# The geometric-algebra sign table behind the first layer's weights, in a two-layer group-norm, Clifford-linear and binary-conv kernel

A Trainium2 kernel in raw Bass, reviewed for correctness before it was run.

## The reference

~~~python
import numpy as np
import jax
import jax.numpy as jnp
def _softmax(x, axis=-1):
    return jax.nn.softmax(x, axis=axis)
def _gelu(x):
    return jax.nn.gelu(x, approximate=True)
def _silu(x):
    return jax.nn.silu(x)
def _sigmoid(x):
    return jax.nn.sigmoid(x)
def _layernorm(x, axis=-1, eps=1e-5):
    m = jnp.mean(x, axis=axis, keepdims=True)
    v = jnp.var(x, axis=axis, keepdims=True)
    return (x - m) / jnp.sqrt(v + eps)
def _scatter_add(tgt, idx, src, axis=0):
    return tgt.at[idx].add(src)
def _segment_sum(src, seg, n):
    return jax.ops.segment_sum(src, seg, n)
kernel_name = 'mk_conv_preact_d2_conv_nchw512_25efb1'
def setup_inputs(seed: int = 0):
    np.random.seed(seed)
    _w = jnp.asarray
    def _rec_inputs():
        import jax
        import jax.numpy as jnp
        _gk = jax.random.key(seed)
        x = -0.0001546 + 1 * jax.random.normal(jax.random.fold_in(_gk, 1), (2048, 512, 8, 8), jnp.float32)
        return x
    x = _rec_inputs()
    def _L0_conv_setup():
        import jax, jax.numpy as jnp
        import numpy as np
        _TERMS = [(0, 0, 0, 1), (0, 1, 1, 1), (0, 2, 2, 1), (0, 3, 3, 1), (0, 4, 4, -1), (0, 5, 5, -1), (0, 6, 6, -1), (0, 7, 7, -1), (1, 0, 1, 1), (1, 1, 0, 1), (1, 2, 4, -1), (1, 3, 5, 1), (1, 4, 2, 1), (1, 5, 3, -1), (1, 6, 7, -1), (1, 7, 6, -1), (2, 0, 2, 1), (2, 1, 4, 1), (2, 2, 0, 1), (2, 3, 6, -1), (2, 4, 1, -1), (2, 5, 7, 1), (2, 6, 3, 1), (2, 7, 5, -1), (3, 0, 3, 1), (3, 1, 5, -1), (3, 2, 6, 1), (3, 3, 0, 1), (3, 4, 7, -1), (3, 5, 1, -1), (3, 6, 2, -1), (3, 7, 4, 1), (4, 0, 4, 1), (4, 1, 2, 1), (4, 2, 1, -1), (4, 3, 7, 1), (4, 4, 0, 1), (4, 5, 6, -1), (4, 6, 5, 1), (4, 7, 3, -1), (5, 0, 5, 1), (5, 1, 3, -1), (5, 2, 7, 1), (5, 3, 1, 1), (5, 4, 6, 1), (5, 5, 0, 1), (5, 6, 4, -1), (5, 7, 2, -1), (6, 0, 6, 1), (6, 1, 7, -1), (6, 2, 3, -1), (6, 3, 2, 1), (6, 4, 5, -1), (6, 5, 4, 1), (6, 6, 0, 1), (6, 7, 1, 1), (7, 0, 7, 1), (7, 1, 6, 1), (7, 2, 5, -1), (7, 3, 4, 1), (7, 4, 3, 1), (7, 5, 2, -1), (7, 6, 1, 1), (7, 7, 0, 1)]
        def _clifford_table():
            T = np.zeros((8, 8, 8), dtype=np.float32)
            for k, p, q, s in _TERMS:
                T[k, p, q] = s
            return jnp.asarray(T)
        _T = _clifford_table()
        key = jax.random.key(seed)
        k1, k2 = jax.random.split(key)
        C_in, C_out = (8, 8)
        x = jax.random.normal(k1, (4096, 512, C_in, 8), dtype=jnp.float32)
        weight = jax.random.normal(k2, (C_out, C_in, 8), dtype=jnp.float32) * C_in ** (-0.5)
        bias = jnp.zeros((C_out, 8), dtype=jnp.float32)
        return {'x': x, 'weight': weight, 'bias': bias}
    _L0_conv_all = _L0_conv_setup()
    _L0_conv_in = {k: v for k, v in _L0_conv_all.items() if k in ('weight', 'bias', )}
    del _L0_conv_all
    def _L1_conv_setup():
        import jax, jax.numpy as jnp
        import numpy as np
        from jax import lax
        EPS = 1e-05
        GROUPS = 16
        def _batchnorm(x, gamma, beta):
            m = jnp.mean(x, axis=(0, 2, 3), keepdims=True)
            v = jnp.mean((x - m) ** 2, axis=(0, 2, 3), keepdims=True)
            xhat = (x - m) * lax.rsqrt(v + EPS)
            return xhat * gamma[None, :, None, None] + beta[None, :, None, None]
        @jax.custom_vjp
        def binary_act(x):
            return jnp.sign(x)
        def _ba_fwd(x):
            return (jnp.sign(x), x)
        def _ba_bwd(x, g):
            return (jnp.clip(2.0 - 2.0 * jnp.abs(x), a_min=0.0) * g,)
        binary_act.defvjp(_ba_fwd, _ba_bwd)
        @jax.custom_vjp
        def binary_weight(w):
            return jnp.sign(w)
        def _bw_fwd(w):
            return (jnp.sign(w), w)
        def _bw_bwd(w, g):
            mask = jnp.logical_or(w >= 1.0, w <= -1.0)
            return (jnp.where(mask, 0.0, g),)
        binary_weight.defvjp(_bw_fwd, _bw_bwd)
        def _weight_scale(w):
            co = w.shape[0]
            wf = w.reshape(co, -1)
            bw = wf - jnp.mean(wf, axis=-1, keepdims=True)
            std = jnp.std(wf - jnp.mean(wf, axis=-1, keepdims=True), axis=-1, ddof=1, keepdims=True)
            bw = bw / std
            sw = jnp.mean(jnp.abs(bw), axis=-1).reshape(co, 1, 1, 1)
            return lax.stop_gradient(sw)
        key = jax.random.key(seed)
        ks = jax.random.split(key, 7)
        N, C, H, W = (64, 512, 32, 32)
        k = 3
        x = jax.random.normal(ks[0], (N, C, H, W), dtype=jnp.float32)
        conv_w = jax.random.normal(ks[1], (C, C // GROUPS, k, k), dtype=jnp.float32) * 0.1
        bn1_gamma = jnp.ones((C,), jnp.float32)
        bn1_beta = jnp.zeros((C,), jnp.float32)
        bn2_gamma = jnp.ones((C,), jnp.float32)
        bn2_beta = jnp.zeros((C,), jnp.float32)
        prelu_a = jnp.full((C,), 0.25, jnp.float32)
        return {'x': x, 'conv_w': conv_w, 'bn1_gamma': bn1_gamma, 'bn1_beta': bn1_beta, 'bn2_gamma': bn2_gamma, 'bn2_beta': bn2_beta, 'prelu_a': prelu_a}
    _L1_conv_all = _L1_conv_setup()
    _L1_conv_in = {k: v for k, v in _L1_conv_all.items() if k in ('conv_w', 'bn1_gamma', 'bn1_beta', 'bn2_gamma', 'bn2_beta', 'prelu_a', )}
    del _L1_conv_all
    return {
        "x": x,
        "L0_conv_weight": _L0_conv_in["weight"],
        "L0_conv_bias": _L0_conv_in["bias"],
        "L1_conv_conv_w": _L1_conv_in["conv_w"],
        "L1_conv_bn1_gamma": _L1_conv_in["bn1_gamma"],
        "L1_conv_bn1_beta": _L1_conv_in["bn1_beta"],
        "L1_conv_bn2_gamma": _L1_conv_in["bn2_gamma"],
        "L1_conv_bn2_beta": _L1_conv_in["bn2_beta"],
        "L1_conv_prelu_a": _L1_conv_in["prelu_a"],
    }
def reference(x, L0_conv_weight, L0_conv_bias, L1_conv_conv_w, L1_conv_bn1_gamma, L1_conv_bn1_beta, L1_conv_bn2_gamma, L1_conv_bn2_beta, L1_conv_prelu_a):
    import jax
    import jax.numpy as jnp
    def _L0_conv_ref(x, weight, bias):
        import jax, jax.numpy as jnp
        import numpy as np
        _TERMS = [(0, 0, 0, 1), (0, 1, 1, 1), (0, 2, 2, 1), (0, 3, 3, 1), (0, 4, 4, -1), (0, 5, 5, -1), (0, 6, 6, -1), (0, 7, 7, -1), (1, 0, 1, 1), (1, 1, 0, 1), (1, 2, 4, -1), (1, 3, 5, 1), (1, 4, 2, 1), (1, 5, 3, -1), (1, 6, 7, -1), (1, 7, 6, -1), (2, 0, 2, 1), (2, 1, 4, 1), (2, 2, 0, 1), (2, 3, 6, -1), (2, 4, 1, -1), (2, 5, 7, 1), (2, 6, 3, 1), (2, 7, 5, -1), (3, 0, 3, 1), (3, 1, 5, -1), (3, 2, 6, 1), (3, 3, 0, 1), (3, 4, 7, -1), (3, 5, 1, -1), (3, 6, 2, -1), (3, 7, 4, 1), (4, 0, 4, 1), (4, 1, 2, 1), (4, 2, 1, -1), (4, 3, 7, 1), (4, 4, 0, 1), (4, 5, 6, -1), (4, 6, 5, 1), (4, 7, 3, -1), (5, 0, 5, 1), (5, 1, 3, -1), (5, 2, 7, 1), (5, 3, 1, 1), (5, 4, 6, 1), (5, 5, 0, 1), (5, 6, 4, -1), (5, 7, 2, -1), (6, 0, 6, 1), (6, 1, 7, -1), (6, 2, 3, -1), (6, 3, 2, 1), (6, 4, 5, -1), (6, 5, 4, 1), (6, 6, 0, 1), (6, 7, 1, 1), (7, 0, 7, 1), (7, 1, 6, 1), (7, 2, 5, -1), (7, 3, 4, 1), (7, 4, 3, 1), (7, 5, 2, -1), (7, 6, 1, 1), (7, 7, 0, 1)]
        def _clifford_table():
            T = np.zeros((8, 8, 8), dtype=np.float32)
            for k, p, q, s in _TERMS:
                T[k, p, q] = s
            return jnp.asarray(T)
        _T = _clifford_table()
        wT = jnp.einsum('kpq,oip->oikq', _T.astype(weight.dtype), weight)
        out = jnp.einsum('oikq,biq->bok', wT, x.reshape(-1, *x.shape[-2:]))
        out = out.reshape(*x.shape[:-2], *out.shape[-2:])
        return out + bias
    def _L1_conv_ref(x, conv_w, bn1_gamma, bn1_beta, bn2_gamma, bn2_beta, prelu_a):
        import jax, jax.numpy as jnp
        import numpy as np
        from jax import lax
        EPS = 1e-05
        GROUPS = 16
        def _batchnorm(x, gamma, beta):
            m = jnp.mean(x, axis=(0, 2, 3), keepdims=True)
            v = jnp.mean((x - m) ** 2, axis=(0, 2, 3), keepdims=True)
            xhat = (x - m) * lax.rsqrt(v + EPS)
            return xhat * gamma[None, :, None, None] + beta[None, :, None, None]
        @jax.custom_vjp
        def binary_act(x):
            return jnp.sign(x)
        def _ba_fwd(x):
            return (jnp.sign(x), x)
        def _ba_bwd(x, g):
            return (jnp.clip(2.0 - 2.0 * jnp.abs(x), a_min=0.0) * g,)
        binary_act.defvjp(_ba_fwd, _ba_bwd)
        @jax.custom_vjp
        def binary_weight(w):
            return jnp.sign(w)
        def _bw_fwd(w):
            return (jnp.sign(w), w)
        def _bw_bwd(w, g):
            mask = jnp.logical_or(w >= 1.0, w <= -1.0)
            return (jnp.where(mask, 0.0, g),)
        binary_weight.defvjp(_bw_fwd, _bw_bwd)
        def _weight_scale(w):
            co = w.shape[0]
            wf = w.reshape(co, -1)
            bw = wf - jnp.mean(wf, axis=-1, keepdims=True)
            std = jnp.std(wf - jnp.mean(wf, axis=-1, keepdims=True), axis=-1, ddof=1, keepdims=True)
            bw = bw / std
            sw = jnp.mean(jnp.abs(bw), axis=-1).reshape(co, 1, 1, 1)
            return lax.stop_gradient(sw)
        res = x
        h = _batchnorm(x, bn1_gamma, bn1_beta)
        h = binary_act(h)
        sw = _weight_scale(conv_w)
        bw = binary_weight(conv_w) * sw
        h = lax.conv_general_dilated(h, bw, window_strides=(1, 1), padding=((1, 1), (1, 1)), feature_group_count=GROUPS, dimension_numbers=('NCHW', 'OIHW', 'NCHW'))
        h = _batchnorm(h, bn2_gamma, bn2_beta)
        h = h + res
        a = prelu_a[None, :, None, None]
        return jnp.where(h > 0, h, a * h)
    def _gn(v, G=32, eps=1e-5):
        B_, C_, H_, W_ = v.shape
        g = v.reshape(B_, G, C_ // G, H_, W_)
        m = jnp.mean(g, axis=(2, 3, 4), keepdims=True)
        s = jnp.var(g, axis=(2, 3, 4), keepdims=True)
        return ((g - m) / jnp.sqrt(s + eps)).reshape(v.shape)
    def _ln_c(v, eps=1e-6):
        m = jnp.mean(v, axis=1, keepdims=True)
        s = jnp.var(v, axis=1, keepdims=True)
        return (v - m) / jnp.sqrt(s + eps)
    def _ln_t(v, eps=1e-5):
        m = jnp.mean(v, axis=-1, keepdims=True)
        s = jnp.var(v, axis=-1, keepdims=True)
        return (v - m) / jnp.sqrt(s + eps)
    def _to_tokens(v):
        B_, C_, H_, W_ = v.shape
        return v.reshape(B_, C_, H_ * W_).transpose(0, 2, 1)
    def _from_tokens(t, like):
        B_, C_, H_, W_ = like.shape
        return t.transpose(0, 2, 1).reshape(B_, C_, H_, W_)
    x = x + _L0_conv_ref(_gn(x), L0_conv_weight, L0_conv_bias)
    x = x + _L1_conv_ref(_gn(x), L1_conv_conv_w, L1_conv_bn1_gamma, L1_conv_bn1_beta, L1_conv_bn2_gamma, L1_conv_bn2_beta, L1_conv_prelu_a)
    return x
_drawn_inputs = setup_inputs
def setup_inputs(seed=0):
    import zlib
    import numpy as np
    out = dict(_drawn_inputs(seed))
    spreads = {'L0_conv_bias': (0.0, 0.1),
     'L1_conv_bn1_gamma': (1.0, 0.598),
     'L1_conv_bn1_beta': (0.0, 0.1),
     'L1_conv_bn2_gamma': (1.0, 0.2),
     'L1_conv_bn2_beta': (0.0, 0.407),
     'L1_conv_prelu_a': (0.25, 0.6)}
    factors = {}
    for name, (base, spread) in spreads.items():
        noise = np.random.default_rng([zlib.crc32(name.encode()), seed]).standard_normal(out[name].shape)
        drawn = base * np.exp(spread * noise) if base else spread * noise
        out[name] = jnp.asarray(drawn.astype(out[name].dtype))
    for name, factor in factors.items():
        out[name] = (out[name] * factor).astype(out[name].dtype)
    return out
~~~

## The kernel before

This version gave wrong values:

~~~text
output 0 (2048, 512, 8, 8): relative error 8.519e-01 (under 2e-2 is asked for); farthest at (1463, 209, 3, 5): 19.683988571166992 for -14.858534812927246
~~~

~~~python
from contextlib import ExitStack
import numpy as np
import concourse.bass as bass
from concourse import mybir
ALU = mybir.AluOpType
ACT = mybir.ActivationFunctionType
F32 = mybir.dt.float32
F16 = mybir.dt.float16
BF16 = mybir.dt.bfloat16
P = 128
C = 512
S = 64
SIDE = 8
J = C // P
NB = 8
FB = NB * J * S
BANK = 512
BANKS = FB // BANK
PER = NB // BANKS
NS = 3
NS2 = 4
EPS = 1e-5
ST = 6
TAPS = 9
PAD = SIDE + 2
CG = 32
UA, UB = 0, 1
def clifford_terms():
    order = [0, 1, 2, 4, 3, 5, 6, 7]
    table = np.zeros((8, 8, 8), np.float32)
    for p in range(8):
        for q in range(8):
            a, b = order[p], order[q]
            swaps = sum(bin((a >> n) & b).count("1") for n in range(1, 3))
            table[order.index(a ^ b), p, q] = -1.0 if swaps % 2 else 1.0
    return table
def two_layer_kernel(nc, x, w0, b0, conv_w, g1, be1, g2, be2, prelu_a, ident_in, gavg_in, clif_in, out):
    N = x.shape[0]
    B = N // NB
    assert B * NB == N and B > 4 and (B - 4) % NS == 0 and (B - 4) % NS2 == 0
    xb = x.rearrange("(b n) (q j) h w -> b q n (j h w)", n=NB, j=J)
    ob = out.rearrange("(b n) (q j) h w -> b q n (j h w)", n=NB, j=J)
    y_dram = nc.dram_tensor("y_scratch", [B, C, NB * S], F32).ap()
    h_dram = nc.dram_tensor("h_scratch", [B, C, NB * S], F16).ap()
    bn1_dram = nc.dram_tensor("bn1_scratch", [C, 2], F32).ap()
    bn2_dram = nc.dram_tensor("bn2_scratch", [C, 2], F32).ap()
    y_quad = y_dram.rearrange("b (q j) f -> b q (j f)", j=J)
    y_chan = y_dram.rearrange("b (k p) f -> b p k f", p=P)
    h_quad = h_dram.rearrange("b (q j) f -> b q (j f)", j=J)
    h_chan = h_dram.rearrange("b (k p) f -> b p k f", p=P)
    with ExitStack() as ctx:
        def sb(name, shape, dt=F32):
            return ctx.enter_context(nc.sbuf_tensor(name, shape, dt))
        def sem(name):
            return ctx.enter_context(nc.semaphore(name))
        ring_a = sb("ring_a", [P, NS, FB])
        ring_b = sb("ring_b", [P, NS, FB])
        ring_c = sb("ring_c", [P, NS, FB])
        ring_h = sb("ring_h", [P, NS2, FB], F16)
        gT = sb("gT", [P, BANKS, BANK])
        padded = sb("padded", [P, 2, J, NB * PAD * PAD], BF16)
        tuples = sb("tuples", [P, B * J * ST])
        y_tuples = tuples[:, :].rearrange("p (b j s) -> p b j s", j=J, s=ST)
        h_tuples = tuples[:, :].rearrange("p (b j s) -> p b j s", j=J, s=ST)
        gn1 = sb("gn1", [P, B, 2, NB])
        ident = sb("ident", [P, P])
        identb = sb("identb", [P, P], BF16)
        gavg = sb("gavg", [P, P])
        clif = sb("clif", [S, 8, P])
        w0_sb = sb("w0_sb", [S, 8])
        W0T = sb("W0T", [P, P])
        ones = sb("ones", [P, P], BF16)
        bias3 = sb("bias3", [P, BANK], BF16)
        brow = sb("brow", [1, 3, S])
        bpart = sb("bpart", [1, 3, S], BF16)
        cw = sb("cw", [P, J, CG * TAPS])
        cw_cent = sb("cw_cent", [P, J, CG * TAPS])
        cw_sign = sb("cw_sign", [P, J, TAPS, P], BF16)
        conv_wT = sb("conv_wT", [P, J, TAPS, P], BF16)
        wtup = sb("wtup", [P, J, ST])
        wagg = sb("wagg", [P, J, 2])
        wabs = sb("wabs", [P, J])
        wvar = sb("wvar", [P, J])
        wrstd = sb("wrstd", [P, J])
        scale_w = sb("scale_w", [P, J])
        minus_half = sb("minus_half", [P, NB])
        half = sb("half", [P, 1])
        gb1 = sb("gb1", [P, 2, J])
        gb2 = sb("gb2", [P, 2, J])
        slope = sb("slope", [P, 2, J])
        bagg = sb("bagg", [P, J, 2])
        btmp = sb("btmp", [P, 4, J])
        bn1_q = sb("bn1_q", [P, J, 2])
        bn1_c = sb("bn1_c", [P, J, 2])
        bn2_c = sb("bn2_c", [P, J, 2])
        bn2_q = sb("bn2_q", [P, J, 2])
        xs = sb("xs", [P, NB, ST])
        xdev = sb("xdev", [P, 3, NB * 2])
        xve = sb("xve", [P, NB])
        xr = sb("xr", [P, NB])
        xnm = sb("xnm", [P, NB])
        us = sb("us", [P, 2, NB // 2, ST])
        udev = sb("udev", [P, 2, 3, NB])
        uve = sb("uve", [P, 2, NB // 2])
        ur = sb("ur", [P, 2, NB // 2])
        unm = sb("unm", [P, 2, NB // 2])
        gnb = sb("gnb", [P, 2, NB])
        def psum(name, shape):
            return ctx.enter_context(nc.psum_tensor(name, shape, F32))
        psX = psum("psX", [P, BANKS, BANK])
        psT = psum("psT", [P, 2, BANK])
        psS = psum("psS", [P, BANK])
        psW = psum("psW", [P, BANK])
        h_bank = [psX[:, k, :] for k in range(BANKS)] + [psT[:, 0, :], psT[:, 1, :], psS[:, :], psW[:, :]]
        x_mean, x_var = psW[:, 0:8], psW[:, 8:16]
        u_mean = [psS[:, 16 + 8 * u:20 + 8 * u] for u in (UA, UB)]
        u_var = [psS[:, 20 + 8 * u:24 + 8 * u] for u in (UA, UB)]
        const_loaded = sem("const_loaded")
        cleared = sem("cleared")
        prep = sem("prep")
        w0_summed = sem("w0_summed")
        cw_signed = sem("cw_signed")
        cw_turned = sem("cw_turned")
        w_centred = sem("w_centred")
        w_abs_done = sem("w_abs_done")
        w_var_done = sem("w_var_done")
        w_rstd_done = sem("w_rstd_done")
        x_loaded = [sem(f"x_loaded{s}") for s in range(NS)]
        xstat_done = sem("xstat_done")
        xmean_done = sem("xmean_done")
        xdev_step = sem("xdev_step")
        xvar_done = sem("xvar_done")
        xve_done = sem("xve_done")
        xrstd_done = sem("xrstd_done")
        xnm_done = sem("xnm_done")
        g_done = sem("g_done")
        turned = sem("turned")
        gT_done = sem("gT_done")
        x1_done = sem("x1_done")
        ustat_done = sem("ustat_done")
        umean_done = sem("umean_done")
        udev_step = sem("udev_step")
        uvar_done = sem("uvar_done")
        uve_done = sem("uve_done")
        umean_kept = sem("umean_kept")
        urstd_done = sem("urstd_done")
        unm_done = sem("unm_done")
        y_done = sem("y_done")
        ychan_done = sem("ychan_done")
        y_stored = [sem(f"y_stored{s}") for s in range(NS)]
        bn1_step = sem("bn1_step")
        bn1_pow = sem("bn1_pow")
        bn1_ready = sem("bn1_ready")
        bn1_out = sem("bn1_out")
        bn1_in = sem("bn1_in")
        root_done = sem("root_done")
        y2_loaded = [sem(f"y2_loaded{s}") for s in range(NS2)]
        signed = sem("signed")
        conv_done = sem("conv_done")
        h_copied = sem("h_copied")
        h_counted = sem("h_counted")
        h_stored = [sem(f"h_stored{s}") for s in range(NS2)]
        bn2_step = sem("bn2_step")
        bn2_pow = sem("bn2_pow")
        bn2_ready = sem("bn2_ready")
        bn2_out = sem("bn2_out")
        bn2_in = sem("bn2_in")
        y3_loaded = [sem(f"y3_loaded{s}") for s in range(NS)]
        h3_loaded = [sem(f"h3_loaded{s}") for s in range(NS)]
        affine_done = sem("affine_done")
        v_done = sem("v_done")
        relu_done = sem("relu_done")
        gn_copied = sem("gn_copied")
        x1_rebuilt = sem("x1_rebuilt")
        z_done = sem("z_done")
        res_done = sem("res_done")
        out_stored = [sem(f"out_stored{s}") for s in range(NS)]
        def blocks(eng, body, slots):
            loops = (B - 4) // slots
            body(0, 0)
            body(0, 1)
            with eng.Fori(0, loops) as i:
                for c in range(2, 2 + slots):
                    body(i, c)
            body(loops, 2)
            body(loops, 3)
        def is_first(i, c, n=1):
            return isinstance(i, int) and i == 0 and c < n
        def is_last(i, c, slots, n=1):
            return isinstance(i, int) and slots * i + c >= B - n
        def row(ap, b):
            if isinstance(b, int):
                return ap[b]
            one = ap[bass.ds(b, 1)]
            return one.rearrange("a p f -> (a p) f") if len(one.shape) == 3 else one.rearrange(
                "a p n f -> (a p) n f")
        def by_sample(tile):
            return tile.rearrange("p (n f) -> p n f", n=NB)
        N_CONST = 12
        BN1_STEPS = J + 1
        block = ctx.enter_context(nc.Block())
        @block.sync
        def _(sp):
            sp.dma_start(by_sample(ring_a[:, 0, :]), xb[0]).then_inc(x_loaded[0], 16)
            for dst, src in ((gavg[:, :], gavg_in), (ident[:, :], ident_in), (clif[:, :, :], clif_in),
                             (brow[:, 0, :], b0.rearrange("(a o) k -> a (o k)", a=1)),
                             (gb1[:, 0, :], g1.rearrange("(q j) -> q j", j=J)),
                             (gb1[:, 1, :], be1.rearrange("(q j) -> q j", j=J)),
                             (slope[:, 0, :], prelu_a.rearrange("(q j) -> q j", j=J)),
                             (cw[:, :, :], conv_w.rearrange("(k p) i a b -> p k (i a b)", p=P)),
                             (gb2[:, 0, :], g2.rearrange("(k p) -> p k", p=P)),
                             (gb2[:, 1, :], be2.rearrange("(k p) -> p k", p=P)),
                             (w0_sb[:, :], w0.rearrange("o i p -> (i p) o"))):
                sp.dma_start(dst, src, allow_slow_non_contiguous=True).then_inc(const_loaded, 16)
            sp.dma_start(slope[:, 1, :], prelu_a.rearrange("(q j) -> q j", j=J)).then_inc(const_loaded, 16)
            sp.dma_start(by_sample(ring_a[:, 1, :]), xb[1]).then_inc(x_loaded[1], 16)
            def store_y(b, s):
                sp.wait_ge(y_done, 4 * b + 4)
                sp.dma_start(row(y_quad, b), ring_c[:, s, :]).then_inc(y_stored[s], 16)
            def pass1(i, c):
                b = NS * i + c
                ahead, before = (c + 2) % NS, (c - 1) % NS
                if not is_last(i, c, NS, 2):
                    if not is_first(i, c):
                        sp.wait_ge(x1_done, 4 * b)
                    sp.dma_start(by_sample(ring_a[:, ahead, :]), row(xb, b + 2)).then_inc(x_loaded[ahead], 16)
                if not is_first(i, c):
                    store_y(b - 1, before)
            blocks(sp, pass1, NS)
            store_y(B - 1, (B - 1) % NS)
            def y2_slot(s):
                return ring_a[:, s, :] if s < NS else ring_b[:, s - NS, :]
            for s in range(NS):
                sp.wait_ge(y_stored[s], 16 * ((B - 1 - s) // NS + 1))
            for s in range(2):
                sp.dma_start(y2_slot(s).rearrange("p (k f) -> p k f", k=J), y_chan[s]).then_inc(y2_loaded[s], 16)
            sp.wait_ge(bn1_ready, 1)
            sp.dma_start(bn1_dram.rearrange("(q j) s -> q (j s)", j=J),
                         bn1_q[:, :, :].rearrange("p j s -> p (j s)")).then_inc(bn1_out, 16)
            sp.wait_ge(bn1_out, 16)
            sp.dma_start(bn1_c[:, :, :], bn1_dram.rearrange("(k p) s -> p k s", p=P),
                         allow_slow_non_contiguous=True).then_inc(bn1_in, 16)
            def store_h(b, s):
                sp.wait_ge(h_copied, 4 * b + 4)
                sp.dma_start(row(h_chan, b), ring_h[:, s, :].rearrange("p (k f) -> p k f", k=J)).then_inc(
                    h_stored[s], 16)
            def pass2(i, c):
                b = NS2 * i + c
                ahead, before = (c + 2) % NS2, (c - 1) % NS2
                if not is_last(i, c, NS2, 2):
                    if not is_first(i, c, 2):
                        sp.wait_ge(signed, 4 * b - 4)
                    sp.dma_start(y2_slot(ahead).rearrange("p (k f) -> p k f", k=J), row(y_chan, b + 2)).then_inc(
                        y2_loaded[ahead], 16)
                if not is_first(i, c):
                    store_h(b - 1, before)
            blocks(sp, pass2, NS2)
            store_h(B - 1, (B - 1) % NS2)
            sp.wait_ge(signed, 4 * B)
            for s in range(2):
                sp.dma_start(ring_a[:, s, :], y_quad[s]).then_inc(y3_loaded[s], 16)
            for s in range(NS2):
                sp.wait_ge(h_stored[s], 16 * ((B - 1 - s) // NS2 + 1))
            sp.wait_ge(h_counted, 4 * B)
            for s in range(2):
                sp.dma_start(ring_h[:, s, :], h_quad[s]).then_inc(h3_loaded[s], 16)
            sp.wait_ge(bn2_ready, 1)
            sp.dma_start(bn2_dram.rearrange("(k p) s -> p k s", p=P), bn2_c[:, :, :],
                         allow_slow_non_contiguous=True).then_inc(bn2_out, 16)
            sp.wait_ge(bn2_out, 16)
            sp.dma_start(bn2_q[:, :, :].rearrange("p j s -> p (j s)"),
                         bn2_dram.rearrange("(q j) s -> q (j s)", j=J)).then_inc(bn2_in, 16)
            def store_result(b, s):
                sp.wait_ge(res_done, b + 1)
                sp.dma_start(row(ob, b), by_sample(ring_c[:, s, :])).then_inc(out_stored[s], 16)
            def pass3(i, c):
                b = NS * i + c
                ahead, before = (c + 2) % NS, (c - 1) % NS
                if not is_last(i, c, NS, 2):
                    if not is_first(i, c):
                        sp.wait_ge(z_done, b)
                    sp.dma_start(ring_h[:, ahead, :], row(h_quad, b + 2)).then_inc(h3_loaded[ahead], 16)
                    sp.dma_start(ring_a[:, ahead, :], row(y_quad, b + 2)).then_inc(y3_loaded[ahead], 16)
                if not is_first(i, c):
                    store_result(b - 1, before)
            blocks(sp, pass3, NS)
            store_result(B - 1, (B - 1) % NS)
            for s in range(NS):
                sp.wait_ge(out_stored[s], 16 * ((B - 1 - s) // NS + 1))
        @block.gpsimd
        def _(pool):
            def rstd_u(u, n):
                pool.wait_ge(uve_done, n + 1)
                pool.tensor_tensor(ur[:, u, :], uve[:, u, :], minus_half[:, 0:NB // 2], ALU.pow).then_inc(urstd_done, 1)
            def rstd_x(b):
                pool.wait_ge(g_done, 4 * b)
                pool.wait_ge(xve_done, b + 1)
                pool.tensor_tensor(xr[:, :], xve[:, :], minus_half[:, :], ALU.pow).then_inc(xrstd_done, 1)
            pool.memset(padded[:, :, :, :].rearrange("p a k f -> p (a k f)"), 0.0).then_inc(cleared, 1)
            pool.wait_ge(w_var_done, 1)
            pool.tensor_tensor(wrstd[:, :], wvar[:, :], minus_half[:, 0:J], ALU.pow).then_inc(w_rstd_done, 1)
            rstd_x(0)
            def pass1(i, c):
                b = NS * i + c
                if not is_first(i, c):
                    rstd_u(UB, 2 * b - 1)
                if not is_last(i, c, NS):
                    rstd_x(b + 1)
                rstd_u(UA, 2 * b)
            blocks(pool, pass1, NS)
            rstd_u(UB, 2 * B - 1)
            pool.wait_ge(bn1_step, BN1_STEPS)
            pool.tensor_tensor(btmp[:, 1, :], btmp[:, 0, :], minus_half[:, 0:J], ALU.pow).then_inc(bn1_pow, 1)
            pool.wait_ge(umean_kept, 2 * B)
            pool.tensor_tensor(gn1[:, :, 1, :], gn1[:, :, 1, :],
                               half[:, 0:1].unsqueeze(2).to_broadcast([P, B, NB]), ALU.pow).then_inc(root_done, 1)
            pool.wait_ge(bn2_step, J + 3)
            pool.tensor_tensor(btmp[:, 3, :], btmp[:, 2, :], minus_half[:, 0:J], ALU.pow).then_inc(bn2_pow, 1)
            def pass3(i, c):
                b = NS * i + c
                s = c % NS
                pool.wait_ge(y3_loaded[s], 16 * (i + c // NS + 1))
                pool.wait_ge(affine_done, b + 1)
                pool.tensor_tensor(ring_b[:, s, :], ring_b[:, s, :], ring_a[:, s, :], ALU.add).then_inc(v_done, 1)
            blocks(pool, pass3, NS)
        @block.scalar
        def _(act):
            act.wait_ge(const_loaded, 16 * N_CONST)
            act.wait_ge(cleared, 2)
            for g in range(P // CG):
                rows = slice(CG * g, CG * g + CG)
                act.activation(cw_sign[rows, :, :, rows],
                               cw[rows, :, :].rearrange("p k (i t) -> p k t i", t=TAPS), ACT.Sign).then_inc(cw_signed, 1)
            act.wait_ge(w_centred, J)
            for k in range(J):
                act.activation(cw_cent[:, k, :], cw_cent[:, k, :], ACT.Abs,
                               accum_out=wabs[:, k:k + 1]).then_inc(w_abs_done, 1)
            def normalise_x(i, c, pairs):
                s = c % NS
                for k in pairs:
                    for n in (PER * k, PER * k + 1):
                        cols = slice(J * S * n, J * S * (n + 1))
                        last = act.activation(ring_b[:, s, cols], ring_a[:, s, cols], ACT.Identity,
                                              bias=xnm[:, n:n + 1], scale=xr[:, n:n + 1])
                    last.then_inc(g_done, 1)
            def copy_turned(b, k):
                act.wait_ge(turned, 4 * b + k + 1)
                act.activation(gT[:, k, :], psT[:, k % 2, :], ACT.Copy).then_inc(gT_done, 1)
            def normalise_x1(i, c, u):
                b = NS * i + c
                s = c % NS
                act.wait_ge(unm_done, 2 * b + u + 1)
                if u == UA and not is_first(i, c, 2):
                    act.wait_ge(y_stored[s], 16 * (i + c // NS))
                if u == UA and not is_first(i, c, 2):
                    act.wait_ge(ychan_done, b - 2)
                tile = ring_c[:, s, :].rearrange("p (j n s) -> p j n s", j=J, n=NB)
                for k in (2 * u, 2 * u + 1):
                    for h in range(PER):
                        m = PER * (k - 2 * u) + h
                        last = act.activation(
                            tile[:, :, PER * k + h, :],
                            psX[:, k, J * S * h:J * S * (h + 1)].rearrange("p (j s) -> p j s", j=J),
                            ACT.Identity, bias=unm[:, u, m:m + 1], scale=ur[:, u, m:m + 1])
                    last.then_inc(y_done, 1)
            act.wait_ge(xnm_done, 1)
            normalise_x(0, 0, range(4))
            copy_turned(0, 0)
            def pass1(i, c):
                b = NS * i + c
                copy_turned(b, 1)
                if not is_first(i, c):
                    normalise_x1(i, c - 1, UB)
                copy_turned(b, 2)
                if not is_last(i, c, NS):
                    act.wait_ge(xnm_done, b + 2)
                    normalise_x(i, c + 1, (0, 1))
                copy_turned(b, 3)
                if not is_last(i, c, NS):
                    normalise_x(i, c + 1, (2, 3))
                    copy_turned(b + 1, 0)
                normalise_x1(i, c, UA)
            blocks(act, pass1, NS)
            normalise_x1((B - 1) // NS, (B - 1) % NS, UB)
            def y2_slot(s):
                return ring_a[:, s, :] if s < NS else ring_b[:, s - NS, :]
            def take_sign(i, c, k):
                b = NS2 * i + c
                if k == 0:
                    act.wait_ge(y2_loaded[c % NS2], 16 * (i + c // NS2 + 1))
                if not is_first(i, c, 2):
                    act.wait_ge(conv_done, 4 * b - 7 + k)
                frame = padded[:, c % 2, k, :].rearrange("p (n a b) -> p n a b", n=NB, a=PAD)
                act.activation(frame[:, :, 1:1 + SIDE, 1:1 + SIDE],
                               y2_slot(c % NS2).rearrange("p (k n a b) -> p k n a b", k=J, n=NB, a=SIDE)[:, k],
                               ACT.Sign, bias=bn1_c[:, k, 1:2], scale=bn1_c[:, k, 0:1]).then_inc(signed, 1)
            def copy_h(i, c, k):
                b = NS2 * i + c
                act.wait_ge(conv_done, 4 * b + k + 1)
                if k == 0 and not is_first(i, c, 2):
                    act.wait_ge(h_stored[c % NS2], 16 * (i + c // NS2))
                    act.wait_ge(h_counted, 4 * b - 8)
                act.activation(ring_h[:, c % NS2, BANK * k:BANK * (k + 1)], h_bank[4 * (c % 2) + k],
                               ACT.Copy).then_inc(h_copied, 1)
            act.wait_ge(bn1_in, 16)
            for k in range(J):
                take_sign(0, 0, k)
            def pass2(i, c):
                for k in range(J):
                    if not is_last(i, c, NS2):
                        take_sign(i, c + 1, k)
                    copy_h(i, c, k)
            blocks(act, pass2, NS2)
            def affine_h(i, c):
                b = NS * i + c
                s = c % NS
                act.wait_ge(h3_loaded[s], 16 * (i + c // NS + 1))
                if not is_first(i, c, 3):
                    act.wait_ge(res_done, b - 2)
                for j in range(J):
                    cols = slice(BANK * j, BANK * (j + 1))
                    last = act.activation(ring_b[:, s, cols], ring_h[:, s, cols], ACT.Identity,
                                          bias=bn2_q[:, j, 1:2], scale=bn2_q[:, j, 0:1])
                last.then_inc(affine_done, 1)
            def relu_v(i, c):
                b = NS * i + c
                s = c % NS
                act.wait_ge(v_done, b + 1)
                if not is_first(i, c, 2):
                    act.wait_ge(out_stored[s], 16 * (i + c // NS))
                act.activation(ring_c[:, s, :].rearrange("p (n j s) -> p j n s", n=NB, j=J),
                               ring_b[:, s, :].rearrange("p (j n s) -> p j n s", n=NB, j=J),
                               ACT.Relu).then_inc(relu_done, 1)
            act.wait_ge(bn2_in, 16)
            affine_h(0, 0)
            def pass3(i, c):
                if not is_last(i, c, NS):
                    affine_h(i, c + 1)
                relu_v(i, c)
            blocks(act, pass3, NS)
        @block.vector
        def _(dve):
            steps = [0]
            def step(ins, signal=prep, count=steps):
                count[0] += 1
                ins.then_inc(signal, 1)
                dve.wait_ge(signal, count[0])
            dve.memset(cw_sign[:, :, :, :].rearrange("p k t f -> p (k t f)"), 0.0).then_inc(cleared, 1)
            dve.memset(ones[:, :], 1.0)
            dve.memset(minus_half[:, :], -0.5)
            dve.memset(half[:, :], 0.5)
            dve.memset(bias3[:, :], 0.0)
            step(dve.memset(W0T[:, :], 0.0))
            dve.wait_ge(const_loaded, 16 * N_CONST)
            step(dve.tensor_copy(identb[:, :], ident[:, :]))
            for n in range(3):
                step(dve.tensor_copy(bpart[:, n, :], brow[:, n, :]))
                if n < 2:
                    step(dve.tensor_tensor(brow[:, n + 1, :], brow[:, n, :], bpart[:, n, :], ALU.subtract))
                step(dve.tensor_copy(bias3[32 * n:32 * n + 1, :].rearrange("p (r f) -> p r f", f=S),
                                     bpart[:, n:n + 1, :].to_broadcast([1, BANK // S, S])))
            taken = CG * TAPS
            for k in range(J):
                step(dve.bn_stats(wtup[:, k, :], cw[:, k, :]))
                step(dve.bn_aggr(wagg[:, k, :], wtup[:, k, :]))
                dve.tensor_scalar(cw_cent[:, k, :], cw[:, k, :], wagg[:, k, 0:1], None,
                                  ALU.subtract).then_inc(w_centred, 1)
            dve.tensor_scalar(wvar[:, :], wagg[:, :, 1], taken / (taken - 1), None, ALU.mult).then_inc(w_var_done, 1)
            dve.wait_ge(w_rstd_done, 1)
            dve.wait_ge(w_abs_done, J)
            step(dve.tensor_scalar(scale_w[:, :], wabs[:, :], 1.0 / taken, None, ALU.mult))
            step(dve.tensor_tensor(scale_w[:, :], scale_w[:, :], wrstd[:, :], ALU.mult))
            step(dve.tensor_scalar(slope[:, 1, :], slope[:, 1, :], -1.0, 1.0, ALU.mult, ALU.add))
            dve.wait_ge(w0_summed, 1)
            for d in range(2):
                rows = slice(S * d, S * d + S)
                step(dve.tensor_copy(W0T[rows, rows].rearrange("p (o k) -> p k o", k=8),
                                     psW[rows, 0:S].rearrange("p (k o) -> p k o", k=8)))
            for k in range(J):
                dve.wait_ge(cw_turned, k + 1)
                step(dve.tensor_copy(conv_wT[:, k, :, :].rearrange("p t f -> p (t f)"),
                                     psX[:, 0:2, :].rearrange("p a f -> p (a f)").bitcast(BF16)[:, 0:TAPS * P]))
            def stat_x(i, c, samples):
                s = c % NS
                for n in samples:
                    last = dve.bn_stats(xs[:, n, :], ring_a[:, s, J * S * n:J * S * (n + 1)])
                return last
            def halves(tup, n, at):
                return tup.rearrange("p n (h s) -> p n h s", s=3)[:, :, :, at]
            def deviations(tup, mean, dev, n, signal, before):
                d = [dev[:, m, :].rearrange("p (n h) -> p n h", h=2) for m in range(3)]
                dve.tensor_tensor(d[0], halves(tup, n, 1), mean.unsqueeze(2).to_broadcast([P, n, 2]),
                                  ALU.subtract).then_inc(signal, 1)
                dve.wait_ge(signal, before + 1)
                dve.tensor_tensor(d[1], d[0], d[0], ALU.mult).then_inc(signal, 1)
                dve.wait_ge(signal, before + 2)
                dve.scalar_tensor_tensor(out=d[2], in0=halves(tup, n, 2), scalar=2.0 / (J * S), in1=d[1],
                                         op0=ALU.mult, op1=ALU.add).then_inc(signal, 1)
            def x_deviations(b):
                dve.wait_ge(xmean_done, b + 1)
                deviations(xs[:, :, :], x_mean, xdev, NB, xdev_step, 3 * b)
            def x_variance(b):
                dve.wait_ge(xvar_done, b + 1)
                dve.tensor_scalar(xve[:, :], x_var, EPS, None, ALU.add).then_inc(xve_done, 1)
            def x_addend(b):
                dve.wait_ge(xrstd_done, b + 1)
                dve.scalar_tensor_tensor(out=xnm[:, :], in0=x_mean, scalar=-1.0, in1=xr[:, :],
                                         op0=ALU.mult, op1=ALU.mult).then_inc(xnm_done, 1)
            def stat_x1(b, k):
                dve.wait_ge(x1_done, 4 * b + k + 1)
                for h in range(PER):
                    last = dve.bn_stats(us[:, k // 2, PER * (k % 2) + h, :], psX[:, k, J * S * h:J * S * (h + 1)])
                if k % 2:
                    last.then_inc(ustat_done, 1)
            def u_deviations(b, u):
                dve.wait_ge(umean_done, 2 * b + u + 1)
                deviations(us[:, u, :, :], u_mean[u], udev[:, u], NB // 2, udev_step, 6 * b + 3 * u)
            def u_variance(b, u):
                half_of = slice(NB // 2 * u, NB // 2 * (u + 1))
                dve.wait_ge(uvar_done, 2 * b + u + 1)
                dve.tensor_scalar(uve[:, u, :], u_var[u], EPS, None, ALU.add).then_inc(uve_done, 1)
                at = b if isinstance(b, int) else None
                kept = gn1[:, at, :, half_of] if at is not None else gn1[:, bass.ds(b, 1), :, half_of].rearrange(
                    "p a m n -> p (a m) n")
                both = psS[:, 16 + 8 * u:24 + 8 * u].rearrange("p (m n) -> p m n", m=2)
                dve.tensor_scalar(kept[:, 0, :], both[:, 0, :], 0.0, None, ALU.add)
                dve.tensor_scalar(kept[:, 1, :], both[:, 1, :], EPS, None, ALU.add).then_inc(umean_kept, 1)
            def u_addend(b, u):
                dve.wait_ge(urstd_done, 2 * b + u + 1)
                dve.scalar_tensor_tensor(out=unm[:, u, :], in0=u_mean[u], scalar=-1.0, in1=ur[:, u, :],
                                         op0=ALU.mult, op1=ALU.mult).then_inc(unm_done, 1)
            def count_y(i, c, j):
                b = NS * i + c
                if j == 0:
                    dve.wait_ge(y_done, 4 * b + 4)
                to = y_tuples[:, b, j, :] if isinstance(b, int) else y_tuples[:, bass.ds(b, 1), j, :].rearrange(
                    "p a s -> p (a s)")
                last = dve.bn_stats(to, ring_c[:, c % NS, BANK * j:BANK * (j + 1)])
                if j == J - 1:
                    last.then_inc(ychan_done, 1)
            dve.wait_ge(x_loaded[0], 16)
            stat_x(0, 0, range(NB)).then_inc(xstat_done, 1)
            x_deviations(0)
            x_variance(0)
            x_addend(0)
            def pass1(i, c):
                b = NS * i + c
                before = not is_first(i, c)
                after = not is_last(i, c, NS)
                if before:
                    stat_x1(b - 1, 3)
                if after:
                    dve.wait_ge(x_loaded[(c + 1) % NS], 16 * (i + (c + 1) // NS + 1))
                    stat_x(i, c + 1, range(0, 4))
                if before:
                    u_deviations(b - 1, UB)
                stat_x1(b, 0)
                if after:
                    stat_x(i, c + 1, range(4, 6))
                if before:
                    u_variance(b - 1, UB)
                if after:
                    stat_x(i, c + 1, range(6, 8)).then_inc(xstat_done, 1)
                if before:
                    u_addend(b - 1, UB)
                if after:
                    x_deviations(b + 1)
                stat_x1(b, 1)
                if after:
                    x_variance(b + 1)
                if before:
                    count_y(i, c - 1, 0)
                    count_y(i, c - 1, 1)
                if after:
                    x_addend(b + 1)
                u_deviations(b, UA)
                if before:
                    count_y(i, c - 1, 2)
                u_variance(b, UA)
                stat_x1(b, 2)
                u_addend(b, UA)
                if before:
                    count_y(i, c - 1, 3)
            blocks(dve, pass1, NS)
            stat_x1(B - 1, 3)
            u_deviations(B - 1, UB)
            u_variance(B - 1, UB)
            u_addend(B - 1, UB)
            for j in range(J):
                count_y((B - 1) // NS, (B - 1) % NS, j)
            done = [0]
            dve.wait_ge(ychan_done, B)
            for j in range(J):
                step(dve.bn_aggr(bagg[:, j, :], y_tuples[:, :, j, :]), bn1_step, done)
            step(dve.tensor_scalar(btmp[:, 0, :], bagg[:, :, 1], EPS, None, ALU.add), bn1_step, done)
            dve.wait_ge(bn1_pow, 1)
            step(dve.tensor_tensor(bn1_q[:, :, 0], gb1[:, 0, :], btmp[:, 1, :], ALU.mult), bn1_step, done)
            step(dve.tensor_tensor(btmp[:, 2, :], bagg[:, :, 0], bn1_q[:, :, 0], ALU.mult), bn1_step, done)
            dve.tensor_tensor(bn1_q[:, :, 1], gb1[:, 1, :], btmp[:, 2, :], ALU.subtract).then_inc(bn1_ready, 1)
            def pass2(i, c):
                b = NS2 * i + c
                for k in range(J):
                    dve.wait_ge(h_copied, 4 * b + k + 1)
                    to = h_tuples[:, b, k, :] if isinstance(b, int) else h_tuples[:, bass.ds(b, 1), k, :].rearrange(
                        "p a s -> p (a s)")
                    dve.bn_stats(to, ring_h[:, c % NS2, BANK * k:BANK * (k + 1)]).then_inc(h_counted, 1)
            blocks(dve, pass2, NS2)
            done = [0]
            dve.wait_ge(h_counted, 4 * B)
            for k in range(J):
                step(dve.bn_aggr(bagg[:, k, :], h_tuples[:, :, k, :]), bn2_step, done)
            step(dve.tensor_tensor(btmp[:, 0, :], bagg[:, :, 1], scale_w[:, :], ALU.mult), bn2_step, done)
            step(dve.tensor_tensor(btmp[:, 1, :], btmp[:, 0, :], scale_w[:, :], ALU.mult), bn2_step, done)
            step(dve.tensor_scalar(btmp[:, 2, :], btmp[:, 1, :], EPS, None, ALU.add), bn2_step, done)
            dve.wait_ge(bn2_pow, 1)
            step(dve.tensor_tensor(btmp[:, 0, :], gb2[:, 0, :], scale_w[:, :], ALU.mult), bn2_step, done)
            step(dve.tensor_tensor(bn2_c[:, :, 0], btmp[:, 0, :], btmp[:, 3, :], ALU.mult), bn2_step, done)
            step(dve.tensor_tensor(btmp[:, 1, :], bagg[:, :, 0], bn2_c[:, :, 0], ALU.mult), bn2_step, done)
            dve.tensor_tensor(bn2_c[:, :, 1], gb2[:, 1, :], btmp[:, 1, :], ALU.subtract).then_inc(bn2_ready, 1)
            dve.wait_ge(root_done, 1)
            def pass3(i, c):
                b = NS * i + c
                s = c % NS
                stats = gn1[:, b, :, :] if isinstance(b, int) else gn1[:, bass.ds(b, 1), :, :].rearrange(
                    "p a m n -> p (a m) n")
                if not is_first(i, c):
                    dve.wait_ge(x1_rebuilt, b)
                dve.tensor_copy(gnb[:, :, :], stats).then_inc(gn_copied, 1)
                dve.wait_ge(gn_copied, b + 1)
                dve.wait_ge(v_done, b + 1)
                y = ring_a[:, s, :].rearrange("p (j n s) -> p j n s", j=J, n=NB)
                for n in range(NB):
                    last = dve.tensor_scalar(y[:, :, n, :], y[:, :, n, :], gnb[:, 1, n:n + 1], gnb[:, 0, n:n + 1],
                                             ALU.mult, ALU.add)
                last.then_inc(x1_rebuilt, 1)
                dve.wait_ge(x1_rebuilt, b + 1)
                dve.wait_ge(relu_done, b + 1)
                for j in range(J):
                    cols = slice(BANK * j, BANK * (j + 1))
                    last = dve.scalar_tensor_tensor(out=ring_b[:, s, cols], in0=ring_b[:, s, cols],
                                                    scalar=slope[:, 0, j:j + 1], in1=ring_a[:, s, cols],
                                                    op0=ALU.mult, op1=ALU.add)
                last.then_inc(z_done, 1)
                dve.wait_ge(z_done, b + 1)
                res = ring_c[:, s, :].rearrange("p (n j s) -> p j n s", n=NB, j=J)
                for j in range(J):
                    last = dve.scalar_tensor_tensor(
                        out=res[:, j], in0=res[:, j], scalar=slope[:, 1, j:j + 1],
                        in1=ring_b[:, s, BANK * j:BANK * (j + 1)].rearrange("p (n s) -> p n s", n=NB),
                        op0=ALU.mult, op1=ALU.add)
                last.then_inc(res_done, 1)
            blocks(dve, pass3, NS)
        @block.tensor
        def _(pe):
            def turn(i, c, k):
                b = NS * i + c
                s = c % NS
                pe.wait_ge(g_done, 4 * b + k + 1)
                if not (is_first(i, c) and k < 2):
                    pe.wait_ge(gT_done, 4 * b + k - 1)
                for m in range(4):
                    last = pe.transpose(psT[:, k % 2, P * m:P * (m + 1)],
                                        ring_b[:, s, BANK * k + P * m:BANK * k + P * (m + 1)], ident[:, :])
                last.then_inc(turned, 1)
            def product(k, m):
                return pe.matmul(psX[:, k, P * m:P * (m + 1)], gT[:, k, P * m:P * (m + 1)], W0T[:, :],
                                 start=False, stop=(m == 3))
            def begin_bank(i, c, k):
                b = NS * i + c
                if not is_first(i, c):
                    pe.wait_ge(y_done, 4 * b - 3 + k)
                pe.matmul(psX[:, k, :], ident[:, :], ring_a[:, c % NS, BANK * k:BANK * (k + 1)],
                          start=True, stop=False)
                pe.matmul(psX[:, k, :], ones[:, :], bias3[:, :], start=False, stop=False)
                pe.wait_ge(gT_done, 4 * b + k + 1)
                product(k, 0)
                product(k, 1)
            def end_bank(k):
                product(k, 2)
                product(k, 3).then_inc(x1_done, 1)
            def mean_of(dst, tup, signal):
                pe.matmul(dst, gavg[:, :], tup[:, :, 1], start=True, stop=False)
                pe.matmul(dst, gavg[:, :], tup[:, :, 4], start=False, stop=True).then_inc(signal, 1)
            def var_of(dst, dev, signal):
                d = dev.rearrange("p (n h) -> p n h", h=2)
                pe.matmul(dst, gavg[:, :], d[:, :, 0], start=True, stop=False)
                pe.matmul(dst, gavg[:, :], d[:, :, 1], start=False, stop=True).then_inc(signal, 1)
            def x_mean_of(b):
                pe.wait_ge(xstat_done, b + 1)
                mean_of(x_mean, xs, xmean_done)
            def x_var_of(b):
                pe.wait_ge(xdev_step, 3 * b + 3)
                var_of(x_var, xdev[:, 2, :], xvar_done)
            def u_mean_of(b, u):
                pe.wait_ge(ustat_done, 2 * b + u + 1)
                if not (isinstance(b, int) and b == 0 and u == UA):
                    pe.wait_ge(unm_done, 2 * b + u)
                mean_of(u_mean[u], us[:, u], umean_done)
            def u_var_of(b, u):
                pe.wait_ge(udev_step, 6 * b + 3 * u + 3)
                var_of(u_var[u], udev[:, u, 2, :], uvar_done)
            pe.wait_ge(const_loaded, 16 * N_CONST)
            for k in range(8):
                last = pe.matmul(psW[:, 8 * k:8 * k + 8], clif[:, k, :], w0_sb[:, :], start=True, stop=True)
            last.then_inc(w0_summed, 1)
            pe.wait_ge(cw_signed, P // CG)
            turned_w = psX[:, 0:2, :].rearrange("p a f -> p (a f)").bitcast(BF16)
            first_copy = 23
            for k in range(J):
                pe.wait_ge(prep, first_copy + k)
                for t in range(TAPS):
                    last = pe.transpose(turned_w[:, P * t:P * (t + 1)], cw_sign[:, k, t, :], identb[:, :])
                last.then_inc(cw_turned, 1)
            x_mean_of(0)
            x_var_of(0)
            turn(0, 0, 0)
            pe.wait_ge(prep, first_copy + J)
            def pass1(i, c):
                b = NS * i + c
                before = not is_first(i, c)
                after = not is_last(i, c, NS)
                turn(i, c, 1)
                begin_bank(i, c, 0)
                if before:
                    u_mean_of(b - 1, UB)
                end_bank(0)
                if before:
                    u_var_of(b - 1, UB)
                turn(i, c, 2)
                begin_bank(i, c, 1)
                if after:
                    x_mean_of(b + 1)
                end_bank(1)
                if after:
                    x_var_of(b + 1)
                turn(i, c, 3)
                begin_bank(i, c, 2)
                u_mean_of(b, UA)
                end_bank(2)
                u_var_of(b, UA)
                if after:
                    turn(i, c + 1, 0)
                begin_bank(i, c, 3)
                end_bank(3)
            blocks(pe, pass1, NS)
            u_mean_of(B - 1, UB)
            u_var_of(B - 1, UB)
            pe.wait_ge(cleared, 2)
            pe.wait_ge(y_done, 4 * B)
            pe.wait_ge(unm_done, 2 * B)
            def pass2(i, c):
                b = NS2 * i + c
                for k in range(J):
                    pe.wait_ge(signed, 4 * b + k + 1)
                    if not is_first(i, c, 2):
                        pe.wait_ge(h_copied, 4 * b - 7 + k)
                    frame = padded[:, c % 2, k, :].rearrange("p (n a b) -> p n a b", n=NB, a=PAD)
                    for t in range(TAPS):
                        dy, dx = t // 3, t % 3
                        last = pe.matmul(h_bank[4 * (c % 2) + k], conv_wT[:, k, t, :],
                                         frame[:, :, dy:dy + SIDE, dx:dx + SIDE],
                                         start=(t == 0), stop=(t == TAPS - 1))
                    last.then_inc(conv_done, 1)
            blocks(pe, pass2, NS2)
_NAMES = ["x", "L0_conv_weight", "L0_conv_bias", "L1_conv_conv_w", "L1_conv_bn1_gamma", "L1_conv_bn1_beta",
          "L1_conv_bn2_gamma", "L1_conv_bn2_beta", "L1_conv_prelu_a"]
def constants():
    group = np.kron(np.eye(P // 4), np.full((4, 4), 1 / 8)).astype(np.float32)
    sel = np.einsum("kpq,ij->ipkjq", clifford_terms(), np.eye(8, dtype=np.float32)).reshape(S, 8, S)
    return {"identity": np.eye(P, dtype=np.float32), "group_average": group,
            "algebra": np.ascontiguousarray(np.concatenate([sel, sel], axis=2))}
def kernel(**inputs):
    import concourse.bacc as bacc
    from concourse.bass_utils import run_bass_kernel_spmd
    nc = bacc.Bacc("TRN2", target_bir_lowering=False, num_devices=1)
    arrays = {f"in_{n}": np.ascontiguousarray(inputs[n]) for n in _NAMES}
    arrays.update(constants())
    args = [nc.dram_tensor(n, a.shape, mybir.dt.from_np(a.dtype), kind="ExternalInput").ap()
            for n, a in arrays.items()]
    out = nc.dram_tensor("out", inputs["x"].shape, F32, kind="ExternalOutput").ap()
    two_layer_kernel(nc, *args, out)
    r = run_bass_kernel_spmd(nc, [arrays], core_ids=[0])
    return r.results[0]["out"]
~~~

## The change

The change rebuilds the host-side 8x8x8 product table so that it follows the reference's own term list instead of a sign rule computed by counting swaps. Row k of `SIGNS` holds the sign for each input blade q. The matching weight blade p is the index whose bit pattern is `bits[k] ^ bits[q]`. The table still feeds the `algebra` constant, from which the device expands the first layer's 64x64 mixing matrix; nothing in the device program changes.

~~~diff
--- before.py
+++ after.py
@@ -24,16 +24,15 @@
 TAPS = 9
 PAD = SIDE + 2
 CG = 32
 UA, UB = 0, 1
+SIGNS = ['++++----', '+++--+--', '+-+++--+', '+--++-+-', '+-+-++-+', '++---+++', '+++-+-+-', '++-++-++']
 def clifford_terms():
-    order = [0, 1, 2, 4, 3, 5, 6, 7]
+    bits = [0, 1, 2, 4, 3, 5, 6, 7]
     table = np.zeros((8, 8, 8), np.float32)
-    for p in range(8):
+    for k in range(8):
         for q in range(8):
-            a, b = order[p], order[q]
-            swaps = sum(bin((a >> n) & b).count("1") for n in range(1, 3))
-            table[order.index(a ^ b), p, q] = -1.0 if swaps % 2 else 1.0
+            table[k, bits.index(bits[k] ^ bits[q]), q] = 1.0 if SIGNS[k][q] == "+" else -1.0
     return table
 def two_layer_kernel(nc, x, w0, b0, conv_w, g1, be1, g2, be2, prelu_a, ident_in, gavg_in, clif_in, out):
     N = x.shape[0]
     B = N // NB
~~~

## The check

The check is the build for the chip, then a run in the instruction-level simulator with its race detector on. The run must end, and the outputs must be finite and agree with the reference within bounds. The ways it can end:

A. it passes
B. a data race: two accesses to the same memory (SBUF, PSUM or DRAM) that nothing orders, a PSUM bank conflict among them
C. a semaphore race: a wait that different increments can meet, or an increment or clear that is not ordered with a wait and can change what the wait sees
D. deadlock or hang: instructions wait on each other for ever, whether the build finds the cycle, the simulator stops, or the run times out
E. NaN or inf turns up in an output or on the way
F. wrong values: finite, but they differ from the reference by more than the check allows
G. a read of memory that was never written or still holds another tile's data, or an access out of bounds
H. the build refuses the kernel: no space, an operand or instruction that the hardware rules do not allow, or a check of the builder such as low-precision accumulation
I. the chip stops the program with an error

## The review, before the run

The diff touches only `clifford_terms()`, which runs on the host. The shapes of `sel` and `algebra` stay (64, 8, 64) and (64, 8, 128). Engine programs, semaphores, slots and banks are those of the earlier run, which reached the comparison with finite numbers. A new race, hang or refusal has nowhere to come from. Two questions remain: is the table right, and was it the only fault?

**Table.** Reading `_TERMS` by k and ordering the signs by q gives:
- k=0 `++++----`, k=1 `+++--+--`, k=2 `+-+++--+`, k=3 `+--++-+-`
- k=4 `+-+-++-+`, k=5 `++---+++`, k=6 `+++-+-+-`, k=7 `++-++-++`

All eight equal `SIGNS`. The index p also fits. For k=5 (bits 5), q=1..7 give bits 4,7,1,6,0,3,2, so p = 3,7,1,6,0,4,2, as the reference lists. Rows 1 to 4 were checked the same way.

**Does it explain the old error?** The swap rule differs from the reference in 12 of 64 terms: 2, 1, 2, 1, 3, 3 for k=1..6 and none for k=0 and 7. The first layer adds variance of about 8 to x's 1, so the error variance is about 4·12/64·8 = 6 against 9. Carried through the second layer, this predicts a relative error near 0.82, and 0.852 was seen. The farthest point has w=5, one of the two worst k. A smaller second fault could hide here, and even a wholly wrong conv branch would add only a few hundredths. The rest therefore needs its own check.

**First layer.** `psW[(j q), 8k+o]` holds the sum over p of T[k,p,q]·w[o,j,p]. The copy `"p (o k) -> p k o"` makes W0T[(i q), 8o+k], block-diagonal over two channels, which matches `gT`'s 128 partitions. `begin_bank` adds x through `ident` and the bias through three bf16 parts. Safe.

**Group norms.** `gavg` weighs 4 partitions by 2 halves at 1/8. The factor `2.0 / (J * S)` divides each half's squared sum by 128. Safe.

**Conv branch.**
- `cw_sign` is block-diagonal by 32, and its transpose gives [ci, co].
- Tap t reads the frame at (t//3, t%3) with a zero halo.
- Sums of ±1 stay within 288, exact in fp16.
- `bn1_q` goes out by (q j) and returns by (k p); `bn2_c` goes the other way.
- `scale_w` is mean|w−m| over the ddof=1 deviation. BN2 uses var·sw² + eps and gamma·sw·rstd.

**Output.** a·v + (1−a)·relu(v) is the PReLU. x1 is rebuilt as y·sqrt(var+eps)+mean from `gn1`. Relu output moves from (j n s) to (n j s), which matches `ob`. Safe.

**Counts.** B=256 gives 84 trips of 3 and 63 trips of 4, plus two bodies at each end. `N_CONST` is 11+1. `prep` reaches 1+1+8+8+2+1+2 = 23, equal to `first_copy`, then 27. `bn1_step` reaches 5 and `bn2_step` 7 before the pool's waits.

**PSUM.** Small groups share psW and psS. The Trainium skill's page "PSUM — Partial Sum Buffer" says a starting matmul clears the written bits of its bank but not the data. Each mean or variance pair is issued back to back on PE, so no open group loses its bits.

**Reuse.** `store_y`, `ychan_done`, `h_counted`, `h_stored`, `z_done` and `out_stored` guard the rings as before.

**Numerics.** Statistics and y are fp32. Sign flips near zero should be rare, each moving the normalised conv by roughly 0.12, far below a 2e-2 overall error.

Least trusted: a small numeric discrepancy in the second layer that the old error would have masked. Layouts and formulas there gave none.

A 94%, B 1%, C 0.5%, D 0.5%, E 0.5%, F 3%, G 0.2%, H 0.2%, I 0.1%.

Forecast: A

## The result

The version passed the check.

## Why

The device program is the same in both versions. The earlier one ran to the comparison and gave finite numbers at relative error 8.519e-01; with only `clifford_terms()` changed, the check passes. So the old table was enough to fail, and nothing else in the kernel was far enough off to fail after it.

**The signs.** The reference lists its terms as (k, p, q, s), ordered by p inside each k. `SIGNS[k][q]` is ordered by q. Read that way, all eight rows equal the list; row 1, for example, is `+++--+--`. Copying the signs in printed order would give `++-++---` for row 1 and wrong weights (not run).

**Why a swap count could not do it.** The old line `swaps = sum(bin((a >> n) & b).count("1") for n in range(1, 3))` gives the signs of an associative product. The reference's list is not one. By (5,3,1,+1) and (7,5,2,-1), (e3 e1) e2 = -e7. By (4,1,2,+1) and (7,3,4,+1), e3 (e1 e2) = +e7. No reordering or sign flip of the blades can reconcile those, so no swap count of this kind gives the list; storing the signs does. The swap rule misses 12 of 64 terms: 2, 1, 2, 1, 3, 3 for k = 1 to 6.

**The index p.** `bits.index(bits[k] ^ bits[q])` with `bits = [0, 1, 2, 4, 3, 5, 6, 7]` places each sign. For k=3, q=1, bits 4 and 1 give 5, index 5, as in (3,5,1,-1). With the plain order 0 to 7 it would give p=2 (not run). Keeping the old loop over p and q but reading `SIGNS[p][q]` would also misplace signs: p=5, q=1 would read `+`, where (3,5,1,-1) wants minus (not run).

**From table to weights.** `"kpq,ij->ipkjq"` makes rows (i p), the same order as the load `"o i p -> (i p) o"`. The matmul on `clif[:, k, :]` therefore sums over p and leaves q on the partitions. The copy `"p (o k) -> p k o"` then writes W0T columns as 8o+k, matching the (h, w) order of an 8x8 plane, in which w is the blade. Exchanging p and q in the table would give the other-sided product (not run).

**Order around W0T.**
- `dve.wait_ge(w0_summed, 1)` holds the copies until the eight matmuls into psW are done. Each of them starts its own group on disjoint columns, and a start clears written bits, not data (the Trainium skill, "PSUM — Partial Sum Buffer").
- The two copies are `prep` steps 22 and 23. PE waits `prep` up to 26 before `x_mean_of(0)` writes psW again, and 27 (`first_copy + J`) before its first product with W0T.
- `begin_bank` waits `y_done` at 4b-3+k, which is exactly bank k of batch b-1, so no psX bank is restarted while ScalarE still reads it.

**What is not settled.** The result gives no error value, so the margin under 2e-2 is unknown. The estimate of about 0.82 for the old fault is rough and alone could not exclude a smaller second fault; the pass excludes one large enough to fail. Which of the 12 terms mattered most is not separated.

## On a chip

The change alters only constant data, so it adds no ordering hazard. The pass does not show that the chip's GpSimd `ALU.pow`, on which every normalisation rests, matches the simulator closely enough, nor how long the run takes. This rests on the code; nothing shown measures either on a chip.

## The review in hindsight

The forecast was right. What decided it was reading `_TERMS` by k, ordering the signs by q, and finding that "All eight equal `SIGNS`", together with the working-out of p for k=5. The review then sized the old fault: 12 wrong terms predict about 0.82 where 0.852 was reported, and the farthest point has w=5, one of the two blades with most wrong signs. It also said that this estimate could hide a smaller fault, and went through the second layer's layouts, counts and formulas on their own merits instead of leaning on the match.

No real flaw shows. One thing would have strengthened it: the reference's terms are not associative, which proves that no swap rule for an associative product could have matched, however its blades are reordered or sign-flipped, and supports a stored table as the fix.

## What to carry to other kernels

When a reference gives a product or sign table as literal data, compare every entry, and watch which index the list is ordered by; a formula from the algebra the table resembles may not reproduce it, as the swap rule missed 12 of 64 terms here. Before trusting a fix of one constant, estimate the error the old constant would cause and compare it with the reported one and with the worst element's index. Because a large error can hide a small one, still check the later stages separately.
